# A change to a kernel

A Trainium2 kernel in Tile for eight cores. Each change is traced through the code before it is run; then its result is given, and at the end why.

## The inputs

From the reference program:

~~~python
kernel_name = 'mk_conv_preact_d1_conv_nchw128_r4_14a504'
_drawn_inputs = setup_float32
def setup_float32(seed: int=0):
    np.random.seed(seed)
    _w = jnp.asarray
    def _rec_inputs():
        import jax
        import jax.numpy as jnp
        _gk = jax.random.key(0)
        x = -0.0003957 + 1 * jax.random.normal(jax.random.fold_in(_gk, 1), (32, 32, 56, 56), jnp.float32)
        return x
    x = _rec_inputs()
    def _L0_conv_setup():
        import jax, jax.numpy as jnp
        import numpy as np
        DILATED_KS = (7, 7)
        SCALING = 1.0
        GROUPS = 1
        STRIDE = (1, 1)
        PADDING = (3, 3)
        def construct_kernel(weight, P):
            Hk, Wk = DILATED_KS
            lim_h, lim_w = (Hk // 2, Wk // 2)
            O, Cg, K = weight.shape
            ph = jnp.clip(P[0] * SCALING, -lim_h, lim_h) + lim_h
            pw = jnp.clip(P[1] * SCALING, -lim_w, lim_w) + lim_w
            ih = jnp.floor(ph).astype(jnp.int32)
            iw = jnp.floor(pw).astype(jnp.int32)
            rh = ph - ih
            rw = pw - iw
            cidx = jnp.broadcast_to(jnp.arange(Cg)[:, None], (Cg, K))
            kern = jnp.zeros((O, Cg, Hk, Wk), dtype=weight.dtype)
            corners = [(0, 0, (1 - rh) * (1 - rw)), (0, 1, (1 - rh) * rw), (1, 0, rh * (1 - rw)), (1, 1, rh * rw)]
            for di, dj, frac in corners:
                kern = kern.at[:, cidx, ih + di, iw + dj].add(weight * frac[None], mode='drop')
            return kern
        key = jax.random.key(0)
        k1, k2, k3, k4 = jax.random.split(key, 4)
        x = jax.random.normal(k1, (32, 32, 56, 56), dtype=jnp.float32)
        weight = jax.random.normal(k2, (32, 32, 9), dtype=jnp.float32) * 0.05
        P = jax.random.normal(k3, (2, 32, 9), dtype=jnp.float32)
        bias = jax.random.normal(k4, (32,), dtype=jnp.float32) * 0.05
        return {'x': x, 'weight': weight, 'P': P, 'bias': bias}
    _L0_conv_all = _L0_conv_setup()
    _L0_conv_in = {k: v for k, v in _L0_conv_all.items() if k in ('weight', 'P', 'bias')}
    del _L0_conv_all
    return {'x': x, 'L0_conv_weight': _L0_conv_in['weight'], 'L0_conv_P': _L0_conv_in['P'], 'L0_conv_bias': _L0_conv_in['bias']}
def setup_float32(seed=0):
    import zlib
    import numpy as np
    out = dict(_drawn_inputs(seed))
    spreads = {}
    factors = {}
    for name, (base, spread) in spreads.items():
        noise = np.random.default_rng([zlib.crc32(name.encode()), seed]).standard_normal(out[name].shape)
        drawn = base * np.exp(spread * noise) if base else spread * noise
        out[name] = jnp.asarray(drawn.astype(out[name].dtype))
    for name, factor in factors.items():
        out[name] = (out[name] * factor).astype(out[name].dtype)
    return out
def setup_inputs():
    return {k: jnp.asarray(v).astype(jnp.bfloat16) for k, v in setup_float32(0).items()}
~~~

## The kernel

This version passes the check below.

~~~python
import numpy as np
import ml_dtypes
import concourse.bass as bass
from concourse import mybir
from concourse.masks import make_identity
from concourse.libnrt import (
    PhysicalAddress,
    get_dma_mask_from_physical,
    logical_to_physical_core_id,
)
BF = mybir.dt.bfloat16
F32 = mybir.dt.float32
ALU = mybir.AluOpType
ACT = mybir.ActivationFunctionType
ENG = mybir.EngineType
CH = [10, 8, 8, 8, 8, 8, 6]
H = W = 56
HW = H * W
NP = 31
EPS = 1e-5
NA = 688
NB = [512, 416, 416, 416]
XC = [0, NA, NA + NB[0], 2 * NA + NB[0] + NB[1], HW]
ACOL = [0, XC[2]]
BCOL = [NA, XC[2] + NA, XC[3], XC[3] + NB[2]]
FIRST = CH[0] // 2 + 3
EARLY = (CH[0] + CH[1]) // 2 + 3
MID = (EARLY + NP) // 2
WARM0, WARM1 = 5, 5
def input_shard_spec():
    return {"x": (("core_a", "core_b", "hbm"), None, None, None)}
def _consts():
    cols = {}
    parts = []
    at = 0
    def put(name, a):
        nonlocal at
        cols[name] = (at, at + a.shape[1])
        at += a.shape[1]
        parts.append(a.astype(np.float32))
    p = np.arange(128)
    c = p % 32
    put("sel", c[:, None] == np.arange(32)[None, :])
    b = p // 32
    half = p // 64
    rel = (b[:, None] % 2 == half[None, :]) & (c[:, None] == c[None, :])
    g = (p // 32) % 2
    tau = np.arange(64) // 32
    o = np.arange(64) % 32
    diag = c[:, None] == o[None, :]
    put("m0", diag & (g[:, None] == 1) & (tau[None, :] == 1))
    put("m1", diag & (g[:, None] == 0) & (tau[None, :] == 0))
    return np.concatenate(parts, axis=1).astype(ml_dtypes.bfloat16), cols, rel.astype(np.float32)
def kernel(tc, ins, outs):
    nc = tc.nc
    x, wgt, P, bias = ins["x"], ins["L0_conv_weight"], ins["L0_conv_P"], ins["L0_conv_bias"]
    out = outs[0]
    cnp, ccol, rnp = _consts()
    cdram = nc.inline_tensor(cnp, "ktable")
    rdram = nc.inline_tensor(rnp, "reltable")
    starts = [sum(CH[:k]) for k in range(len(CH))]
    K = len(CH)
    with (
        tc.sbuf_pool(name="s", bufs=1) as sp,
        tc.psum_pool(name="pw", bufs=1) as pw,
        tc.psum_pool(name="pc", bufs=7) as pc,
    ):
      with tc.manual_schedule(engines={ENG.PE, ENG.DVE, ENG.Activation, ENG.Pool, ENG.SP}):
        wp = sp.tile([34, 288], BF, name="wp")
        ct = sp.tile([128, cnp.shape[1]], BF, name="ct")
        xt = sp.tile([128, HW], BF, name="xt")
        xr = sp.tile([128, 2, NP, W], BF, name="xr")
        bt = sp.tile([128, 1], BF, name="bt")
        xf = x[:].rearrange("b c h w -> (b c) (h w)")
        def load_parity(lo, hi):
            for J in range(2):
                for I in range(2):
                    for g in range(2):
                        off = 2 - g
                        u, v = max(lo, off), min(hi, off + 28)
                        p0 = 64 * I + 32 * g
                        nc.sync.dma_start(
                            out=xr[p0 : p0 + 32, J, u:v],
                            in_=x[2 * J + I].rearrange("c (m p) w -> c p m w", p=2)[:, 1 - g, u - off : v - off])
        def load_x(q):
            nc.sync.dma_start(out=xt[:, XC[q] : XC[q + 1]], in_=xf[:, XC[q] : XC[q + 1]])
        load_x(0)
        nc.sync.dma_start(out=wp[0:32, :], in_=wgt[:].rearrange("o c k -> o (c k)"))
        nc.gpsimd.dma_start(out=wp[32:34, :], in_=P[:].rearrange("o c k -> o (c k)"))
        nc.gpsimd.dma_start(out=ct[:], in_=cdram[:])
        for q in range(1, 4):
            load_x(q)
        relf = sp.tile([128, 128], F32, name="relf")
        nc.sync.dma_start(out=relf[:], in_=rdram[:])
        def cc_(name, p0=0, p1=128):
            u, v = ccol[name]
            return ct[p0:p1, u:v]
        warm = sp.tile([128, 448], BF, name="warm")
        nc.vector.memset(warm[:], 0.0)
        dummy = sp.tile([128, 1], F32, name="dummy")
        nc.vector.memset(dummy[:], 1.0)
        epst = sp.tile([128, 1], F32, name="epst")
        nc.vector.memset(epst[:], EPS)
        nc.scalar.activation(dummy[:], dummy[:], ACT.Sqrt)
        idt = sp.tile([34, 34], BF, name="idt")
        make_identity(nc, idt[:])
        xz = sp.tile([128, 1], F32, name="xz")
        nc.gpsimd.tensor_copy(xz[:], xt[:, 0:1])
        yc = sp.tile([128, 7], F32, name="yc")
        for y in range(7):
            nc.vector.memset(yc[:, y : y + 1], y - 3.0)
        rr = sp.tile([128, 2, 2], F32, name="rr")
        nc.vector.memset(rr[:], 0.0)
        st = sp.tile([128, 30], F32, name="st")
        sv = st[:, 24:30].rearrange("p (q k) -> p q k", k=3)
        nc.vector.memset(sv[:, :, 0], float(NA))
        xh = sp.tile([128, 2, NP, W], BF, name="xh")
        for I in range(2):
            nc.vector.memset(xr[64 * I : 64 * I + 32, :, 1], 0.0)
            nc.vector.memset(xr[64 * I + 32 : 64 * I + 64, :, NP - 2], 0.0)
        SY = sp.tile([128, 3, 9, 32], BF, name="SY")
        nc.vector.memset(SY[:, :, 0], 0.0)
        nc.vector.memset(SY[:, :, 8], 0.0)
        wps = [pc.tile([128, 512], F32, name=f"wps{a}", tag="c") for a in range(4)]
        def keep_warm(n):
            for _ in range(n):
                nc.tensor.matmul(wps[3][:, 0:448], warm[:, 0:128], warm[:], start=True, stop=True)
        def bn(k):
            nc.vector.bn_stats(st[:, 6 * k : 6 * k + 6], xt[:, BCOL[k] : BCOL[k] + NB[k]])
        keep_warm(WARM0)
        small = pw.tile([128, 128], F32, name="small")
        wt = small[:, 0:102].rearrange("p (s o) -> p s o", s=3)
        rl = pc.tile([128, 512], F32, name="rl", tag="c")[:, 0:4].rearrange("p (j k) -> p j k", j=2)
        wv = wp[:].rearrange("p (c k) -> p k c", k=9)
        for s in range(3):
            for q in range(4):
                nc.tensor.matmul(wt[32 * q : 32 * q + 32, s, :], wv[:, min(4 * s + q, 8), :], idt[:],
                                 start=True, stop=True, tile_position=(0, 32 * q))
        keep_warm(WARM1)
        pcl = sp.tile([128, 3, 2], F32, name="pcl")
        nc.vector.tensor_scalar(pcl[:], wt[:, :, 32:34], -3.0, 3.0, ALU.max, ALU.min)
        hat = sp.tile([128, 6, 7], F32, name="hat")
        nc.gpsimd.tensor_tensor(
            hat[:],
            pcl[:].rearrange("p s d -> p (s d)").unsqueeze(2).to_broadcast([128, 6, 7]),
            yc[:].unsqueeze(1).to_broadcast([128, 6, 7]),
            ALU.subtract,
        )
        bn(0)
        up = sp.tile([128, 6, 7], F32, name="up")
        nc.gpsimd.tensor_scalar(up[:], hat[:], -1.0, 1.0, ALU.mult, ALU.add)
        hm = sp.tile([128, 6, 7], F32, name="hm")
        nc.vector.scalar_tensor_tensor(hm[:], hat[:], 1.0, up[:], ALU.add, ALU.min)
        hv = hm[:].rearrange("p (s d) y -> p s d y", d=2)
        hy = sp.tile([128, 3, 7], BF, name="hy")
        nc.gpsimd.tensor_scalar(hy[:], hv[:, :, 0, :], 1.0, 0.0, ALU.min, ALU.max)
        T = sp.tile([128, 3, 224], BF, name="T")
        def put_SY(s):
            nc.gpsimd.tensor_tensor(
                SY[:, s, 1:8],
                hy[:, s].unsqueeze(2).to_broadcast([128, 7, 32]),
                cc_("sel").unsqueeze(1).to_broadcast([128, 7, 32]),
                ALU.mult,
            )
        put_SY(0)
        put_SY(1)
        def put_T(s):
            nc.vector.scalar_tensor_tensor(
                T[:, s].rearrange("p (x o) -> p x o", x=7),
                hv[:, s, 1, :].unsqueeze(2).to_broadcast([128, 7, 32]),
                0.0,
                wt[:, s, 0:32].unsqueeze(1).to_broadcast([128, 7, 32]),
                ALU.max,
                ALU.mult,
            )
        wfull = sp.tile([128, 4, 7, 2, 32], BF, name="wfull")
        aord = [3, 2, 0, 1]
        def sum_k(s):
            pairs = [(a, tau) for a in aord for tau in range(2)] if s < 2 else [(a, tau) for tau in range(2) for a in aord]
            for a, tau in pairs:
                    n = 2 * a + tau
                    r0, r1 = (0, 128) if s < 2 else (32 * a, 32 * a + 32)
                    for I in range(2):
                        nc.tensor.matmul(
                            wps[a][64 * I : 64 * I + 64, 224 * tau : 224 * tau + 224],
                            SY[r0:r1, s, n : n + 2].rearrange("p y c -> p (y c)"), T[r0:r1, s],
                            start=s == 0 and tau == 0, stop=s == 2 and tau == 1, tile_position=(r0, 64 * I))
        def put_w(eng, a):
            src = wps[a][:, 0:448].rearrange("p (t x o) -> p x t o", t=2, x=7)
            if eng is nc.scalar:
                eng.copy(wfull[:, a], src)
            else:
                eng.tensor_copy(wfull[:, a], src)
        acc = sp.tile([128, 2, 2], F32, name="acc")
        junk = sp.tile([128, NA], BF, name="junk")
        for q in range(2):
            src = xt[:, ACOL[q] : ACOL[q] + NA]
            nc.scalar.activation(junk[:], src, ACT.Identity, bias=xt[:, 0:1], scale=-1.0, accum_out=acc[:, 0, q : q + 1])
            nc.scalar.activation(junk[:], src, ACT.Square, bias=xt[:, 0:1], scale=-1.0, accum_out=acc[:, 1, q : q + 1])
        sq = sp.tile([128, 2], F32, name="sq")
        nc.gpsimd.tensor_scalar(sv[:, :, 1], acc[:, 0, :], -1.0 / NA, xz[:, 0:1], ALU.mult, ALU.add)
        nc.gpsimd.tensor_tensor(sq[:], acc[:, 0, :], acc[:, 0, :], ALU.mult)
        put_SY(2)
        put_T(0)
        bn(1)
        bn(2)
        put_T(1)
        bn(3)
        nc.vector.scalar_tensor_tensor(sv[:, :, 2], sq[:], -1.0 / NA, acc[:, 1, :], ALU.mult, ALU.add)
        for J in range(2):
            nc.vector.bn_aggr(rr[64 * J : 64 * J + 64, J, :], st[64 * J : 64 * J + 64, :])
        sum_k(0)
        sum_k(1)
        nc.tensor.matmul(rl.rearrange("p j k -> p (j k)"), relf[:], rr[:].rearrange("p j k -> p (j k)"), start=True, stop=True)
        put_T(2)
        sum_k(2)
        std = sp.tile([128, 2], F32, name="std")
        nc.scalar.activation(std[:], rl[:, :, 1], ACT.Sqrt, bias=epst[:, 0:1])
        rstd = sp.tile([128, 2], F32, name="rstd")
        nc.vector.reciprocal(rstd[:], std[:])
        nmr = sp.tile([128, 2], F32, name="nmr")
        def norm(eng, J, u, v):
            src = xr[:, J, u:v]
            dst = xh[:, J, u:v]
            if eng is nc.scalar:
                eng.activation(dst, src, ACT.Identity, bias=nmr[:, J : J + 1], scale=rstd[:, J : J + 1])
            else:
                eng.tensor_scalar(dst, src, rl[:, J, 0:1], rstd[:, J : J + 1], ALU.subtract, ALU.mult)
        load_parity(1, EARLY)
        load_parity(EARLY, NP - 1)
        nc.sync.dma_start(out=bt[:], in_=bias[:].rearrange("(u o) -> u o", u=1).to_broadcast([4, 32]).unsqueeze(2))
        norm(nc.vector, 0, 1, FIRST)
        norm(nc.vector, 1, 1, FIRST)
        for I in range(2):
            nc.vector.memset(xh[64 * I : 64 * I + 32, :, 1], 0.0)
        put_w(nc.scalar, 3)
        put_w(nc.scalar, 2)
        put_w(nc.vector, 1)
        put_w(nc.scalar, 0)
        nc.vector.scalar_tensor_tensor(nmr[:], rl[:, :, 0], -1.0, rstd[:], ALU.mult, ALU.mult)
        bm = sp.tile([128, 1], F32, name="bm")
        for J in range(2):
            hp = slice(64 * J, 64 * J + 64)
            nc.gpsimd.tensor_tensor(bm[hp], rr[hp, J, 0:1], bt[hp], ALU.add)
        wc = sp.tile([128, 2, 2, 64], BF, name="wc")
        for J in range(2):
            for e in range(2):
                nc.vector.scalar_tensor_tensor(
                    wc[:, J, e], cc_(f"m{e}"), std[:, J : J + 1],
                    wfull[:, 1 + e, 3].rearrange("p t o -> p (t o)"), ALU.mult, ALU.add)
        norm(nc.scalar, 0, FIRST, EARLY)
        norm(nc.vector, 1, FIRST, EARLY)
        def late_norm():
            norm(nc.scalar, 0, EARLY, MID)
            norm(nc.vector, 1, EARLY, MID)
            norm(nc.scalar, 0, MID, NP - 1)
            norm(nc.vector, 1, MID, NP - 1)
            for I in range(2):
                nc.vector.memset(xh[64 * I + 32 : 64 * I + 64, :, NP - 2], 0.0)
        osb, rvn, rvf = [], [], []
        def taps(k):
            seq = [0, 2, 3, 1] if k == K - 1 else aord
            last = [(1, 3), (2, 3)]
            first = (seq[0], 3)
            return [first] + [(a, dx) for a in seq for dx in range(7) if (a, dx) not in last + [first]] + last
        def conv(k):
            n = CH[k]
            R0, npair = starts[k] // 2, n // 2
            ps2 = [pc.tile([128, 512], F32, name=f"cv{I}", tag="c") for I in range(2)]
            order = taps(k)
            for i, (a, dx) in enumerate(order):
                r0 = 1 if k == 0 and a == 0 else 0
                r1 = npair - 1 if k == K - 1 and a == 3 else npair
                c0, c1 = max(0, 3 - dx), W - max(0, dx - 3)
                for I in range(2):
                    for J in range(2):
                        if dx == 3 and a in (1, 2):
                            lhsT = wc[64 * I : 64 * I + 64, J, a - 1, :]
                        else:
                            lhsT = wfull[64 * I : 64 * I + 64, a, dx].rearrange("p t o -> p (t o)")
                        rhs = xh[64 * I : 64 * I + 64, J, R0 + a + r0 : R0 + a + r1, c0 + dx - 3 : c1 + dx - 3]
                        ov = ps2[I][64 * J : 64 * J + 64, 0 : npair * W].rearrange("p (r w) -> p r w", w=W)
                        nc.tensor.matmul(
                            ov[:, r0:r1, c0:c1], lhsT, rhs,
                            start=i == 0, stop=i == len(order) - 1, tile_position=(64 * I, 64 * J))
            return ps2
        def evac(k, ps2):
            n = CH[k]
            N = n // 2 * W
            ok = sp.tile([128, n * W], BF, name=f"osb{k}")
            ov = ok[:].rearrange("p (r t w) -> p r t w", t=2, w=W)
            for J in range(2):
                for I in range(2):
                    b = 2 * J + I
                    for tau in range(2):
                        src = ps2[I][64 * J + 32 * tau : 64 * J + 32 * tau + 32, 0:N].rearrange("p (r w) -> p r w", w=W)
                        dst = ov[32 * b : 32 * b + 32, :, 1 - tau, :]
                        sc = bm[32 * b : 32 * b + 32, 0:1]
                        if I == 0:
                            nc.vector.tensor_scalar(dst, src, sc, None, ALU.add)
                        else:
                            nc.scalar.activation(dst, src, ACT.Identity, bias=sc, scale=1.0)
            osb.append(ok)
            rvn.append(sp.tile([128, 3, n * W], BF, name=f"rvn{k}"))
            rvf.append(sp.tile([128, 4, n * W], BF, name=f"rvf{k}"))
        for k in range(K):
            ps2 = conv(k)
            if k == 0:
                late_norm()
            evac(k, ps2)
        of = out[:].rearrange("b c h w -> (b c) (h w)")
        orr = out[:].rearrange("(r b) c h w -> (b c) r (h w)", b=4)
        allrv = [r[:] for r in rvn + rvf]
        with tc.collective(replica_groups=[list(range(8))], shared_outs=allrv, sems=3 * K) as cc:
            for arm in tc.SwitchCoreId([ENG.Pool, ENG.SP], n=512):
                rank = arm.logical % 8
                root = arm.logical - rank
                me = arm.pa.phys
                phys = lambda lg: logical_to_physical_core_id(lg, arm.node_id_4, trn_type="TRN2")
                if rank != 0:
                    dst = phys(root)
                    pa = PhysicalAddress.from_phys(dst, node_id=arm.node_id_4)
                    mask = get_dma_mask_from_physical(me, dst)
                    for k in range(K):
                        for h in (0, 64):
                            slot = rvn[k][h : h + 64, rank - 1] if rank < 4 else rvf[k][h : h + 64, rank - 4]
                            cc.remote_dma(slot, osb[k][h : h + 64], remote_sem=cc.sems[3 * k + (2 if rank >= 4 else h // 64)],
                                          pid=pa.pnc, routing_id=pa.rid, dma_engine_mask=mask)
                else:
                    cc.wait_entry_barrier(synchronizes=allrv)
                    cnt = lambda rs: sum(bin(get_dma_mask_from_physical(phys(root + r), me)).count("1") for r in rs)
                    for k in range(K):
                        for h in range(2):
                            cc.wait_inc(cc.sems[3 * k + h], cnt(range(1, 4)), acquire=[rvn[k][64 * h : 64 * h + 64]])
                        cc.wait_inc(cc.sems[3 * k + 2], 2 * cnt(range(4, 8)), acquire=[rvf[k][:]])
                    for k, n in enumerate(CH):
                        a, b = starts[k] * W, (starts[k] + n) * W
                        nc.sync.dma_start(out=of[0:128, a:b], in_=osb[k][:])
                        for h0, h1 in [(0, 64), (64, 128)] if k == K - 2 else [(0, 128)]:
                            nc.sync.dma_start(out=orr[h0:h1, 1:4, a:b], in_=rvn[k][h0:h1])
                        nc.sync.dma_start(out=orr[:, 4:8, a:b], in_=rvf[k][:])
~~~

## The check

Each version is built for the chip and then run in the instruction-level simulator with its race detector on. The run must end, and the outputs must be finite and agree with the reference within bounds. A version can fail by a data race, a semaphore race, a deadlock, NaN or inf, wrong values, a read of memory that it has not written, or a refusal by the build. The simulator fills memory that was never written with NaN and refuses most reads of bytes that still belong to an earlier tile. Tile gives a tile its slot at its first write; tiles of one tag take their slots in the order in which the code first writes them, while other ready work may be reordered; a deadlock over slots is found when the kernel is built.

## Change 1, to the kernel above

~~~diff
--- before.py
+++ after.py
@@ -13,19 +13,17 @@
 ALU = mybir.AluOpType
 ACT = mybir.ActivationFunctionType
 ENG = mybir.EngineType
-CH = [10, 8, 8, 8, 8, 8, 6]
+CH = [8, 8, 10, 12, 10, 8]
 H = W = 56
 HW = H * W
-NP = 31
+NS = 58
+YS = [0, 2, 4, 6, 1, 3, 5]
 EPS = 1e-5
 NA = 688
 NB = [512, 416, 416, 416]
 XC = [0, NA, NA + NB[0], 2 * NA + NB[0] + NB[1], HW]
 ACOL = [0, XC[2]]
 BCOL = [NA, XC[2] + NA, XC[3], XC[3] + NB[2]]
-FIRST = CH[0] // 2 + 3
-EARLY = (CH[0] + CH[1]) // 2 + 3
-MID = (EARLY + NP) // 2
 WARM0, WARM1 = 5, 5
 def input_shard_spec():
     return {"x": (("core_a", "core_b", "hbm"), None, None, None)}
@@ -41,15 +39,10 @@
     p = np.arange(128)
     c = p % 32
     put("sel", c[:, None] == np.arange(32)[None, :])
-    b = p // 32
-    half = p // 64
-    rel = (b[:, None] % 2 == half[None, :]) & (c[:, None] == c[None, :])
-    g = (p // 32) % 2
-    tau = np.arange(64) // 32
-    o = np.arange(64) % 32
-    diag = c[:, None] == o[None, :]
-    put("m0", diag & (g[:, None] == 1) & (tau[None, :] == 1))
-    put("m1", diag & (g[:, None] == 0) & (tau[None, :] == 0))
+    s = p // 32
+    put("blk", s[:, None] == np.arange(4)[None, :])
+    put("res", (s[:, None] == 1) & (c[:, None] == np.arange(32)[None, :]))
+    rel = c[:, None] == c[None, :]
     return np.concatenate(parts, axis=1).astype(ml_dtypes.bfloat16), cols, rel.astype(np.float32)
 def kernel(tc, ins, outs):
     nc = tc.nc
@@ -69,19 +62,16 @@
         wp = sp.tile([34, 288], BF, name="wp")
         ct = sp.tile([128, cnp.shape[1]], BF, name="ct")
         xt = sp.tile([128, HW], BF, name="xt")
-        xr = sp.tile([128, 2, NP, W], BF, name="xr")
+        xr = sp.tile([128, 4, NS, W], BF, name="xr")
         bt = sp.tile([128, 1], BF, name="bt")
         xf = x[:].rearrange("b c h w -> (b c) (h w)")
-        def load_parity(lo, hi):
-            for J in range(2):
-                for I in range(2):
-                    for g in range(2):
-                        off = 2 - g
-                        u, v = max(lo, off), min(hi, off + 28)
-                        p0 = 64 * I + 32 * g
-                        nc.sync.dma_start(
-                            out=xr[p0 : p0 + 32, J, u:v],
-                            in_=x[2 * J + I].rearrange("c (m p) w -> c p m w", p=2)[:, 1 - g, u - off : v - off])
+        def load_shift(lo, hi):
+            for s in range(4):
+                off = 3 - 2 * s
+                u, v = max(lo, off), min(hi, off + H)
+                nc.sync.dma_start(
+                    out=xr[32 * s : 32 * s + 32, :, u:v].rearrange("p b q w -> p b (q w)"),
+                    in_=x[:, :, u - off : v - off, :].rearrange("b c h w -> c b (h w)"))
         def load_x(q):
             nc.sync.dma_start(out=xt[:, XC[q] : XC[q + 1]], in_=xf[:, XC[q] : XC[q + 1]])
         load_x(0)
@@ -108,29 +98,32 @@
         nc.gpsimd.tensor_copy(xz[:], xt[:, 0:1])
         yc = sp.tile([128, 7], F32, name="yc")
         for y in range(7):
-            nc.vector.memset(yc[:, y : y + 1], y - 3.0)
-        rr = sp.tile([128, 2, 2], F32, name="rr")
-        nc.vector.memset(rr[:], 0.0)
+            nc.vector.memset(yc[:, y : y + 1], YS[y] - 3.0)
+        mv = sp.tile([128, 2], F32, name="mv")
+        rr = sp.tile([128, 4, 2], F32, name="rr")
         st = sp.tile([128, 30], F32, name="st")
         sv = st[:, 24:30].rearrange("p (q k) -> p q k", k=3)
         nc.vector.memset(sv[:, :, 0], float(NA))
-        xh = sp.tile([128, 2, NP, W], BF, name="xh")
-        for I in range(2):
-            nc.vector.memset(xr[64 * I : 64 * I + 32, :, 1], 0.0)
-            nc.vector.memset(xr[64 * I + 32 : 64 * I + 64, :, NP - 2], 0.0)
-        SY = sp.tile([128, 3, 9, 32], BF, name="SY")
-        nc.vector.memset(SY[:, :, 0], 0.0)
-        nc.vector.memset(SY[:, :, 8], 0.0)
-        wps = [pc.tile([128, 512], F32, name=f"wps{a}", tag="c") for a in range(4)]
+        top = [(0, 0, 3), (32, 0, 1)]
+        bottom = [(64, 55, 57), (96, 53, 57)]
+        xh = sp.tile([128, 4, NS, W], BF, name="xh")
+        xp = xh[:].rearrange("p b (m t) w -> p b m t w", t=2)
+        xq = xr[:].rearrange("p b (m t) w -> p b m t w", t=2)
+        df = [sp.tile([128, 4, H // 2, W], BF, name=f"df{i}") for i in range(2)]
+        for p0, u, v in top + bottom:
+            nc.gpsimd.memset(xr[p0 : p0 + 32, :, u:v], 0.0)
+        SY = sp.tile([128, 3, 8, 32], BF, name="SY")
+        nc.vector.memset(SY[:, :, 7], 0.0)
+        wps = [pc.tile([128, 512], F32, name=f"wps{a}", tag="c") for a in range(3)]
         def keep_warm(n):
             for _ in range(n):
-                nc.tensor.matmul(wps[3][:, 0:448], warm[:, 0:128], warm[:], start=True, stop=True)
+                nc.tensor.matmul(wps[2][:, 0:448], warm[:, 0:128], warm[:], start=True, stop=True)
         def bn(k):
             nc.vector.bn_stats(st[:, 6 * k : 6 * k + 6], xt[:, BCOL[k] : BCOL[k] + NB[k]])
         keep_warm(WARM0)
         small = pw.tile([128, 128], F32, name="small")
         wt = small[:, 0:102].rearrange("p (s o) -> p s o", s=3)
-        rl = pc.tile([128, 512], F32, name="rl", tag="c")[:, 0:4].rearrange("p (j k) -> p j k", j=2)
+        rl = pc.tile([128, 512], F32, name="rl", tag="c")[:, 0:8].rearrange("p (j k) -> p j k", j=4)
         wv = wp[:].rearrange("p (c k) -> p k c", k=9)
         for s in range(3):
             for q in range(4):
@@ -157,7 +150,7 @@
         T = sp.tile([128, 3, 224], BF, name="T")
         def put_SY(s):
             nc.gpsimd.tensor_tensor(
-                SY[:, s, 1:8],
+                SY[:, s, 0:7],
                 hy[:, s].unsqueeze(2).to_broadcast([128, 7, 32]),
                 cc_("sel").unsqueeze(1).to_broadcast([128, 7, 32]),
                 ALU.mult,
@@ -173,24 +166,14 @@
                 ALU.max,
                 ALU.mult,
             )
-        wfull = sp.tile([128, 4, 7, 2, 32], BF, name="wfull")
-        aord = [3, 2, 0, 1]
+        wfull = sp.tile([128, 3, 7, 32], BF, name="wfull")
         def sum_k(s):
-            pairs = [(a, tau) for a in aord for tau in range(2)] if s < 2 else [(a, tau) for tau in range(2) for a in aord]
-            for a, tau in pairs:
-                    n = 2 * a + tau
-                    r0, r1 = (0, 128) if s < 2 else (32 * a, 32 * a + 32)
-                    for I in range(2):
-                        nc.tensor.matmul(
-                            wps[a][64 * I : 64 * I + 64, 224 * tau : 224 * tau + 224],
-                            SY[r0:r1, s, n : n + 2].rearrange("p y c -> p (y c)"), T[r0:r1, s],
-                            start=s == 0 and tau == 0, stop=s == 2 and tau == 1, tile_position=(r0, 64 * I))
-        def put_w(eng, a):
-            src = wps[a][:, 0:448].rearrange("p (t x o) -> p x t o", t=2, x=7)
-            if eng is nc.scalar:
-                eng.copy(wfull[:, a], src)
-            else:
-                eng.tensor_copy(wfull[:, a], src)
+            for i, (bank, at, e) in enumerate([(1, 0, 0), (1, 0, 1), (0, 0, 0), (0, 224, 1)]):
+                r0, r1 = (0, 128) if s < 2 else (32 * i, 32 * i + 32)
+                nc.tensor.matmul(
+                    wps[bank][:, at : at + 224],
+                    SY[r0:r1, s, 4 * e : 4 * e + 4].rearrange("p y c -> p (y c)"), T[r0:r1, s],
+                    start=s == 0 and i % 2 == 0, stop=s == 2 and i % 2 == 1, tile_position=(r0, 0))
         acc = sp.tile([128, 2, 2], F32, name="acc")
         junk = sp.tile([128, NA], BF, name="junk")
         for q in range(2):
@@ -207,111 +190,112 @@
         put_T(1)
         bn(3)
         nc.vector.scalar_tensor_tensor(sv[:, :, 2], sq[:], -1.0 / NA, acc[:, 1, :], ALU.mult, ALU.add)
-        for J in range(2):
-            nc.vector.bn_aggr(rr[64 * J : 64 * J + 64, J, :], st[64 * J : 64 * J + 64, :])
+        nc.vector.bn_aggr(mv[:], st[:])
+        nc.vector.tensor_tensor(
+            rr[:], mv[:].unsqueeze(1).to_broadcast([128, 4, 2]), cc_("blk").unsqueeze(2).to_broadcast([128, 4, 2]), ALU.mult)
         sum_k(0)
         sum_k(1)
         nc.tensor.matmul(rl.rearrange("p j k -> p (j k)"), relf[:], rr[:].rearrange("p j k -> p (j k)"), start=True, stop=True)
         put_T(2)
         sum_k(2)
-        std = sp.tile([128, 2], F32, name="std")
+        std = sp.tile([128, 4], F32, name="std")
         nc.scalar.activation(std[:], rl[:, :, 1], ACT.Sqrt, bias=epst[:, 0:1])
-        rstd = sp.tile([128, 2], F32, name="rstd")
+        rstd = sp.tile([128, 4], F32, name="rstd")
         nc.vector.reciprocal(rstd[:], std[:])
-        nmr = sp.tile([128, 2], F32, name="nmr")
-        def norm(eng, J, u, v):
-            src = xr[:, J, u:v]
-            dst = xh[:, J, u:v]
+        nmr = sp.tile([128, 4], F32, name="nmr")
+        def norm(eng, b, dst, src):
             if eng is nc.scalar:
-                eng.activation(dst, src, ACT.Identity, bias=nmr[:, J : J + 1], scale=rstd[:, J : J + 1])
+                eng.activation(dst, src, ACT.Identity, bias=nmr[:, b : b + 1], scale=rstd[:, b : b + 1])
             else:
-                eng.tensor_scalar(dst, src, rl[:, J, 0:1], rstd[:, J : J + 1], ALU.subtract, ALU.mult)
-        load_parity(1, EARLY)
-        load_parity(EARLY, NP - 1)
+                eng.tensor_scalar(dst, src, rl[:, b, 0:1], rstd[:, b : b + 1], ALU.subtract, ALU.mult)
+        def diff(i, r0, r1):
+            nc.vector.tensor_tensor(df[i][:, :, r0:r1], xp[:, :, r0 + i : r1 + i, 0], xp[:, :, r0:r1, 1], ALU.subtract)
+        def prep(k):
+            lo, hi = starts[k] + 1, starts[k] + CH[k] + 1
+            for b in range(4):
+                norm(nc.vector if b == 3 else nc.scalar, b, xh[:, b, lo:hi], xr[:, b, lo:hi])
+            if hi == H + 1:
+                for p0, u, v in bottom:
+                    nc.vector.memset(xh[p0 : p0 + 32, :, u:v], 0.0)
+            for i in range(2):
+                diff(i, lo // 2, hi // 2)
+        load_shift(0, CH[0] + 1)
+        for k in range(1, K):
+            load_shift(starts[k] + 1, starts[k] + CH[k] + 1)
         nc.sync.dma_start(out=bt[:], in_=bias[:].rearrange("(u o) -> u o", u=1).to_broadcast([4, 32]).unsqueeze(2))
-        norm(nc.vector, 0, 1, FIRST)
-        norm(nc.vector, 1, 1, FIRST)
-        for I in range(2):
-            nc.vector.memset(xh[64 * I : 64 * I + 32, :, 1], 0.0)
-        put_w(nc.scalar, 3)
-        put_w(nc.scalar, 2)
-        put_w(nc.vector, 1)
-        put_w(nc.scalar, 0)
-        nc.vector.scalar_tensor_tensor(nmr[:], rl[:, :, 0], -1.0, rstd[:], ALU.mult, ALU.mult)
+        n0 = CH[0] // 2
+        for b in range(4):
+            norm(nc.vector, b, xp[:, b, 0:n0, 1], xq[:, b, 0:n0, 1])
+            if b == 0:
+                nc.vector.scalar_tensor_tensor(nmr[:], rl[:, :, 0], -1.0, rstd[:], ALU.mult, ALU.mult)
+        nc.vector.memset(xh[0:32, :, 1], 0.0)
+        nc.scalar.copy(wfull[:, 0], wps[1][:, 0:224].rearrange("p (x o) -> p x o", x=7))
+        for b in range(4):
+            norm(nc.vector if b < 3 else nc.scalar, b, xp[:, b, 0 : n0 + 1, 0], xq[:, b, 0 : n0 + 1, 0])
+        nc.scalar.copy(wfull[:, 1:3], wps[0][:, 0:448].rearrange("p (e x o) -> p e x o", e=2, x=7))
+        nc.vector.memset(xp[0:32, :, 0:2, 0], 0.0)
+        nc.vector.memset(xh[32:64, :, 0], 0.0)
+        for i in range(2):
+            diff(i, 0, n0)
+        res = sp.tile([128, 4, 32], BF, name="res")
+        nc.gpsimd.tensor_tensor(
+            res[:], std[:].unsqueeze(2).to_broadcast([128, 4, 32]), cc_("res").unsqueeze(1).to_broadcast([128, 4, 32]), ALU.mult)
+        wc = sp.tile([128, 2, 4, 32], BF, name="wc")
+        XI = {YS[i]: i for i in range(7)}
+        for e in (1, 0):
+            nc.gpsimd.tensor_tensor(
+                wc[:, e], res[:], wfull[:, 2 * e, XI[3]].unsqueeze(1).to_broadcast([128, 4, 32]), ALU.add)
         bm = sp.tile([128, 1], F32, name="bm")
-        for J in range(2):
-            hp = slice(64 * J, 64 * J + 64)
-            nc.gpsimd.tensor_tensor(bm[hp], rr[hp, J, 0:1], bt[hp], ALU.add)
-        wc = sp.tile([128, 2, 2, 64], BF, name="wc")
-        for J in range(2):
-            for e in range(2):
-                nc.vector.scalar_tensor_tensor(
-                    wc[:, J, e], cc_(f"m{e}"), std[:, J : J + 1],
-                    wfull[:, 1 + e, 3].rearrange("p t o -> p (t o)"), ALU.mult, ALU.add)
-        norm(nc.scalar, 0, FIRST, EARLY)
-        norm(nc.vector, 1, FIRST, EARLY)
-        def late_norm():
-            norm(nc.scalar, 0, EARLY, MID)
-            norm(nc.vector, 1, EARLY, MID)
-            norm(nc.scalar, 0, MID, NP - 1)
-            norm(nc.vector, 1, MID, NP - 1)
-            for I in range(2):
-                nc.vector.memset(xh[64 * I + 32 : 64 * I + 64, :, NP - 2], 0.0)
+        nc.gpsimd.tensor_tensor(bm[:], mv[:, 0:1], bt[:], ALU.add)
         osb, rvn, rvf = [], [], []
-        def taps(k):
-            seq = [0, 2, 3, 1] if k == K - 1 else aord
-            last = [(1, 3), (2, 3)]
-            first = (seq[0], 3)
-            return [first] + [(a, dx) for a in seq for dx in range(7) if (a, dx) not in last + [first]] + last
         def conv(k):
-            n = CH[k]
-            R0, npair = starts[k] // 2, n // 2
-            ps2 = [pc.tile([128, 512], F32, name=f"cv{I}", tag="c") for I in range(2)]
-            order = taps(k)
-            for i, (a, dx) in enumerate(order):
-                r0 = 1 if k == 0 and a == 0 else 0
-                r1 = npair - 1 if k == K - 1 and a == 3 else npair
-                c0, c1 = max(0, 3 - dx), W - max(0, dx - 3)
-                for I in range(2):
-                    for J in range(2):
-                        if dx == 3 and a in (1, 2):
-                            lhsT = wc[64 * I : 64 * I + 64, J, a - 1, :]
+            n = CH[k] // 2
+            R0 = starts[k] // 2
+            banks = []
+            for j in range(3):
+                ps = pc.tile([128, 512], F32, name=f"cv{j}", tag="c")
+                banks.append(ps)
+                seq = [(dx, False) for dx in (3, 2, 4, 1, 5, 0, 6)]
+                if k == 0 and j == 0:
+                    seq.append((3, True))
+                for i, (dx, only) in enumerate(seq):
+                    c0, c1 = max(0, 3 - dx), W - max(0, dx - 3)
+                    for b in range(4):
+                        if only:
+                            lhsT = res[:, b]
+                        elif dx == 3 and j != 1 and not (k == 0 and j == 0):
+                            lhsT = wc[:, j // 2, b]
                         else:
-                            lhsT = wfull[64 * I : 64 * I + 64, a, dx].rearrange("p t o -> p (t o)")
-                        rhs = xh[64 * I : 64 * I + 64, J, R0 + a + r0 : R0 + a + r1, c0 + dx - 3 : c1 + dx - 3]
-                        ov = ps2[I][64 * J : 64 * J + 64, 0 : npair * W].rearrange("p (r w) -> p r w", w=W)
+                            lhsT = wfull[:, j, XI[dx]]
+                        v = slice(c0 + dx - 3, c1 + dx - 3)
+                        rhs = xp[:, b, R0 : R0 + n, 1, v] if j == 0 else df[j - 1][:, b, R0 : R0 + n, v]
+                        ov = ps[32 * b : 32 * b + 32, 0 : n * W].rearrange("p (r w) -> p r w", w=W)
                         nc.tensor.matmul(
-                            ov[:, r0:r1, c0:c1], lhsT, rhs,
-                            start=i == 0, stop=i == len(order) - 1, tile_position=(64 * I, 64 * J))
-            return ps2
-        def evac(k, ps2):
-            n = CH[k]
-            N = n // 2 * W
-            ok = sp.tile([128, n * W], BF, name=f"osb{k}")
+                            ov[:, :, c0:c1], lhsT, rhs,
+                            start=i == 0, stop=i == len(seq) - 1, tile_position=(0, 32 * b))
+            return banks
+        def evac(k, banks):
+            n = CH[k] // 2
+            ok = sp.tile([128, CH[k] * W], BF, name=f"osb{k}")
             ov = ok[:].rearrange("p (r t w) -> p r t w", t=2, w=W)
-            for J in range(2):
-                for I in range(2):
-                    b = 2 * J + I
-                    for tau in range(2):
-                        src = ps2[I][64 * J + 32 * tau : 64 * J + 32 * tau + 32, 0:N].rearrange("p (r w) -> p r w", w=W)
-                        dst = ov[32 * b : 32 * b + 32, :, 1 - tau, :]
-                        sc = bm[32 * b : 32 * b + 32, 0:1]
-                        if I == 0:
-                            nc.vector.tensor_scalar(dst, src, sc, None, ALU.add)
-                        else:
-                            nc.scalar.activation(dst, src, ACT.Identity, bias=sc, scale=1.0)
+            sb = sp.tile([128, n * W], F32, name=f"sb{k}")
+            nc.scalar.activation(sb[:], banks[0][:, 0 : n * W], ACT.Identity, bias=bm[:, 0:1], scale=1.0)
+            sv = sb[:].rearrange("p (r w) -> p r w", w=W)
+            for i in range(2):
+                nc.vector.tensor_tensor(
+                    ov[:, :, i, :], banks[1 + i][:, 0 : n * W].rearrange("p (r w) -> p r w", w=W), sv, ALU.add)
             osb.append(ok)
-            rvn.append(sp.tile([128, 3, n * W], BF, name=f"rvn{k}"))
-            rvf.append(sp.tile([128, 4, n * W], BF, name=f"rvf{k}"))
+            rvn.append(sp.tile([128, 3, CH[k] * W], BF, name=f"rvn{k}"))
+            rvf.append(sp.tile([128, 4, CH[k] * W], BF, name=f"rvf{k}"))
         for k in range(K):
-            ps2 = conv(k)
-            if k == 0:
-                late_norm()
-            evac(k, ps2)
+            banks = conv(k)
+            if k + 1 < K:
+                prep(k + 1)
+            evac(k, banks)
         of = out[:].rearrange("b c h w -> (b c) (h w)")
         orr = out[:].rearrange("(r b) c h w -> (b c) r (h w)", b=4)
         allrv = [r[:] for r in rvn + rvf]
-        with tc.collective(replica_groups=[list(range(8))], shared_outs=allrv, sems=3 * K) as cc:
+        with tc.collective(replica_groups=[list(range(8))], shared_outs=allrv, sems=2 * K) as cc:
             for arm in tc.SwitchCoreId([ENG.Pool, ENG.SP], n=512):
                 rank = arm.logical % 8
                 root = arm.logical - rank
@@ -322,20 +306,17 @@
                     pa = PhysicalAddress.from_phys(dst, node_id=arm.node_id_4)
                     mask = get_dma_mask_from_physical(me, dst)
                     for k in range(K):
-                        for h in (0, 64):
-                            slot = rvn[k][h : h + 64, rank - 1] if rank < 4 else rvf[k][h : h + 64, rank - 4]
-                            cc.remote_dma(slot, osb[k][h : h + 64], remote_sem=cc.sems[3 * k + (2 if rank >= 4 else h // 64)],
-                                          pid=pa.pnc, routing_id=pa.rid, dma_engine_mask=mask)
+                        slot = rvn[k][:, rank - 1] if rank < 4 else rvf[k][:, rank - 4]
+                        cc.remote_dma(slot, osb[k][:], remote_sem=cc.sems[2 * k + rank // 4],
+                                      pid=pa.pnc, routing_id=pa.rid, dma_engine_mask=mask)
                 else:
                     cc.wait_entry_barrier(synchronizes=allrv)
                     cnt = lambda rs: sum(bin(get_dma_mask_from_physical(phys(root + r), me)).count("1") for r in rs)
                     for k in range(K):
-                        for h in range(2):
-                            cc.wait_inc(cc.sems[3 * k + h], cnt(range(1, 4)), acquire=[rvn[k][64 * h : 64 * h + 64]])
-                        cc.wait_inc(cc.sems[3 * k + 2], 2 * cnt(range(4, 8)), acquire=[rvf[k][:]])
+                        cc.wait_inc(cc.sems[2 * k], cnt(range(1, 4)), acquire=[rvn[k][:]])
+                        cc.wait_inc(cc.sems[2 * k + 1], cnt(range(4, 8)), acquire=[rvf[k][:]])
                     for k, n in enumerate(CH):
                         a, b = starts[k] * W, (starts[k] + n) * W
                         nc.sync.dma_start(out=of[0:128, a:b], in_=osb[k][:])
-                        for h0, h1 in [(0, 64), (64, 128)] if k == K - 2 else [(0, 128)]:
-                            nc.sync.dma_start(out=orr[h0:h1, 1:4, a:b], in_=rvn[k][h0:h1])
+                        nc.sync.dma_start(out=orr[:, 1:4, a:b], in_=rvn[k][:])
                         nc.sync.dma_start(out=orr[:, 4:8, a:b], in_=rvf[k][:])
~~~

### Trace

1. Hunks in order.
- `CH` has six chunks summing to 56; `NS`, `YS` are new and `FIRST/EARLY/MID` go.
- Constants: `blk`, `res` replace `m0`, `m1`; `rel` sums over equal channels.
- `xr`, `xh` become [128,4,58,56], with four shifted copies loaded by `load_shift`.
- `mv`, `rr` [128,4,2], `df` ×2 and pad memsets are added; `SY` has 8 slots, `wps` 3 tiles, `rl` 8 columns.
- `sum_k` writes banks `wps[1]` and `wps[0]`.
- Norm, diff, `res`, `wc`, `conv` (3 banks per chunk) and `evac` (`sb`) are rewritten.
- The collective has 2K semaphores and whole-tile remote DMAs.

2. Is the algebra right? Partition 32s+c, row u holds input row u−3+2s, so `xp[m,t]` holds 2m+t−3+2s. With E = taps 0,2,4,6 and O = taps 1,3,5, an even output row is E·xp[m,0] + O·xp[m,1]; an odd one is E·xp[m,1] + O·xp[m+1,0]. The code forms (E+O)·xp[m,1], adding E·df0 or O·df1, where `diff` is `xp[:, :, r0 + i : r1 + i, 0] - xp[:, :, r0:r1, 1]`. These agree. `wfull[:,0]` is the sum from `wps[1]`; `wfull[:,1:3]` holds E and O from `wps[0]`. The order follows `YS`, and `XI[dx]` undoes it for columns.

3. Is the residual right? Centre tap y=3 is O slot 1, partitions 32–63, matching `res`. Bank 0 adds std·x[2m]; bank 2 adds std·(x[2m+1]−x[2m]). The odd sum is std·x[2m+1]. For k=0, j=0 the plain weight is used and `(3, True)` adds `res` once. `bm` adds mean and bias per (b,o). This is correct.

4. Statistics: `mv` is per (b,c), `blk` spreads it by batch, and `relf` sums over the four partitions of one channel, so `rl[p,b]` is the mean and variance of (b,c). All 30 columns of `st` are written before `bn_aggr`.

5. Are rows read before being written? First trip: `load_shift(0, 9)`. s=0 loads rows 3–8 and the memset covers 0–2; s=1 loads 1–8 plus memset row 0. The first norms cover odd rows 1,3,5,7 and even rows 0,2,4,6,8, and `diff(i,0,4)` reads up to row 8. Middle, `prep(2)`: lo=17, hi=27; `diff` takes pairs 8–12, reading rows 16–26. Row 16 came from `prep(1)`. Last: lo=49, hi=57; s=2 loads to 54 and s=3 to 52, and the pads 55–56 and 53–56 come from `bottom`. `diff` 24–28 reads to row 56. Row 57 is never read. Normalised pads are zeroed again before `diff`: `xh[0:32, :, 1]`, `xp[0:32, :, 0:2, 0]`, `xh[32:64, :, 0]` and, at hi==57, `bottom`.

6. Slots of tag `c`: first writes run `wps[2]`, `wps[1]`, `wps[0]`, `rl`, then three for conv 0, seven in all. `rl` stays live through `prep(5)`. Conv 1 needs the three wps slots, free after the warm matmuls and both `copy` calls; conv 2 needs conv 0's, free after `evac(0)`. With free slots handed out from a pool, six rotate beside `rl`, and no wait leads back to a later DVE instruction.

7. Conv groups: each b writes its own quadrant, `tile_position=(0, 32 * b)`, one row tile with four column tiles. The first tap dx=3 covers all columns with `start`. The widest row set is 6·56=336 columns, within one bank. `evac` gives each DVE add one PSUM input; ScalarE and VectorE use different banks.

8. Operands: GpSimd's `res`, `wc` and `bm` take only SBUF tiles. `nmr` is written on DVE before ScalarE's first norm. New space is about 26 KB more per row copy for `xr`/`xh` than the old 7 KB each, plus 25 KB for `df`; with 44 KB of receive tiles the sum stays well under the limit.

9. `sum_k`, s=0 and 1: r0=0, r1=128. Bank 1 starts at i=0, and i=1 adds on the same columns. Bank 0 starts at i=2; i=3 at columns 224–447 finds cleared bits and overwrites, later passes accumulate. The values are right, and tap 8 is replicated in all four row groups at s=2, so each group may supply it.

10. `sum_k(2)`: `r0, r1 = ... (32 * i, 32 * i + 32)` with `tile_position=(r0, 0)`. The list is `(1, 0, 0), (1, 0, 1), (0, 0, 0), (0, 224, 1)`. i=0: row tile 0, bank 1, columns 0–223, all 128 partitions. i=1: row tile 32, same bank, columns and quadrants. i=2 and i=3: row tiles 64 and 96, both in bank 0. Does anything order the two writes? They are consecutive on the PE queue. The Trainium skill's PSUM page says different row tiles cannot access the same bank at the same time, that software must synchronise them, and that two such TensorE writes into one bank × quadrant raise a collision. The TensorE page says matmuls in distinct row groups run concurrently, starting about 4 ns apart, while 224 columns stream far longer. In-order completion therefore does not separate them.

11. Could Tile separate them? It leaves two TensorE instructions with queue order alone, which is insufficient across row tiles of one tiling mode; the Tile page's remedy is to give each row tile its own PSUM tile. The removed code had that: at s=2, `r0 = 32 * a` paired with `wps[a]`, one row tile per bank. The new list loses the pairing, and no intervening instruction or wait lies between i=0 and i=1. The finding stands: a PSUM bank conflict.

12. Collective: each rank sends one DMA per chunk; root waits `cnt(range(1, 4))` on 2k and `cnt(range(4, 8))` on 2k+1. One sender group per semaphore, every DMA counted once, and `acquire` names the full tiles. This closes.

13. Weighing: layout, algebra, slots and semaphores hold. bf16 rounding of `df` adds modest error. The only fault found is step 10's overlap, which the issue order makes happen on every schedule and before the convolution. The forecast is a data race on PSUM banks; the doubt is whether the check models row-tile overlap, since the final values would otherwise be right.

Verdict before the run: it fails with a data race (chance of passing: 36 in 100).

### Result

The version failed with a data race.

~~~text
concourse.bass_interp.WorkerRaceCondition: Worker process crashed during simulation: 1 (exit code 1), 2 (exit code 1), 3 (exit code 1), 4 (exit code 1), 5 (exit code 1), 6 (exit code 1), 7 (exit code 1), 8 (exit code 1)
Worker 1 raised bass_rust.PsumBankConflict: PSUM bank conflict (core 0): PE WRITE(wps1_155) and the earlier PE WRITE(wps1_155) both use PSUM bank 7, partitions 0-31, and nothing orders them: the earlier instruction is PE instruction #63 and engine PE is only synchronized with PE instructions through #34. PSUM collision: two Tensor Engine matmuls from different row tiles (stationary operands at SBUF partitions 0 and 32, tiling mode 32x128) write the same PSUM bank quadrant (partitions 0-127 and 0-127) without ordering. The PE array runs different row tiles of one tiling mode concurrently; on tr [cut]
Prior Instruction I-224 :  PE Matmult wait:S[DVE_88]>=24 out=[dt.float32@wps1_155_set:[[512, 128], [1, 224]]] in=[dt.bfloat16@T_192_set+448:[[672, 32], [1, 224]], dt.bfloat16@SY_152_set+512:[[768, 32], [1, 128]]] start_tensor_calc=False stop_tensor_calc=False tile_size=(32, 128) tile_position=(0, 0) ldweights=False  layer=timed_kernel
Current Instruction I-225 :  PE Matmult out=[dt.float32@wps1_155_set:[[512, 128], [1, 224]]] in=[dt.bfloat16@T_192_set+21952:[[672, 32], [1, 224]], dt.bfloat16@SY_152_set+25216:[[768, 32], [1, 128]]] start_tensor_calc=False stop_tensor_calc=True tile_size=(32, 128) tile_position=(32, 0) ldweights=False  update:S[PE_88]+=2 layer=timed_kernel
Prior Instruction Traceback:
File "kernel.py", line 200, in kernel
sum_k(2)
File "kernel.py", line 173, in sum_k
nc.tensor.matmul(
~~~

## Trying a fix

Step 10 found this: I-224 (row tile 0) and I-225 (row tile 32) are `sum_k(2)` at i=0 and i=1, both writing `wps1_155`, bank 7. Each bank needs one row tile; `32 * bank` supplies it, and covers the same slip at i=2 and i=3 in `wps[0]`.

~~~diff
--- before.py
+++ after.py
@@ -170,5 +170,5 @@
         def sum_k(s):
             for i, (bank, at, e) in enumerate([(1, 0, 0), (1, 0, 1), (0, 0, 0), (0, 224, 1)]):
-                r0, r1 = (0, 128) if s < 2 else (32 * i, 32 * i + 32)
+                r0, r1 = (0, 128) if s < 2 else (32 * bank, 32 * bank + 32)
                 nc.tensor.matmul(
                     wps[bank][:, at : at + 224],
~~~

At s=2 both writes to `wps[1]` come from row tile 32 and both to `wps[0]` from row tile 0, so queue order suffices within each bank. Tap 8 is replicated in those row groups, so the sums stay the same, and no tile or count changes. The fault stopped the run before the convolution, so a later race or a bound exceeded by the bf16 differences could still show; the algebra and pad rows recount correctly. Chance of passing: 83 in 100.

The patched version passed the check.

The pass confirms that one row tile per bank removes the collision, and that no second fault which the check detects lay behind it; the patched version was not run on a chip. The patch cures the fault. It gives up the row-tile concurrency inside each bank at s=2, while the two banks still use different row tiles. The `wps[0]` half was not tested alone. A separate PSUM tile per row tile, summed afterwards, would also keep the row tiles out of one bank; that was not tried.

## Why change 1 failed

The rule comes from the Trainium skill's PSUM page: matmuls from different row tiles of one tiling mode may not write one bank × quadrant at the same time, and software must order them. Queue order alone does not do so. Before the change, s=2 used `32 * a` with `wps[a]`, so each bank had one row tile. A chip would be harmed: that page measured error 1004 at four or more fp32 columns per matmul.

The trace in hindsight. The forecast was right; steps 10 and 11 decided it. Step 8's "44 KB of receive tiles" is right, since `rvn` and `rvf` hold 7·56·56·2 = 43,904 bytes per partition, but its sum leaves out `osb` with 6,272 and the new fp32 `sb` tiles with another 6,272. Step 8's "about 26 KB more per row copy" is false: 25,984 bytes is the new size, against 6,944 before, so growth is 19,040 each. The total still fits, since the build produced a program. Step 6's slot return rested on a guess about the allocator; the failing version already built and reached the simulator, and the patched version's pass confirms that no slot deadlock exists. Step 13's doubt whether the check models row tiles is settled: it does. Its view that nothing else was wrong is borne out by the pass.

To carry over. When a change regroups row-tiled matmuls over fewer PSUM tiles, list row tile against bank for every matmul, and require that no bank × quadrant is written by two different row tiles of one tiling mode with only PE queue order between them.
